# A change to a kernel

A Trainium2 kernel in Tile for eight cores. Each change is traced through the code before it is run; then its result is given, and at the end why.

## The inputs

From the reference program:

~~~python
kernel_name = 'mk_flamingo_gated_d1_seqx_r2_4315b5'
~~~

The reference program's inputs, by name, type and shape, before any split over the cores:

~~~text
x: bfloat16 [2, 2048, 512]
ctx_1024: bfloat16 [2, 154, 512]
g_xattn: bfloat16 [1]
g_ffn: bfloat16 [1]
L0_xattn_W_kv: bfloat16 [512, 1024]
L0_xattn_b_kv: bfloat16 [1024]
L0_xattn_W_o: bfloat16 [512, 512]
L0_xattn_b_o: bfloat16 [512]
L0_ffn_router_w: bfloat16 [512, 8]
L0_ffn_router_b: bfloat16 [8]
L0_ffn_w1: bfloat16 [8, 512, 2048]
L0_ffn_b1: bfloat16 [8, 2048]
L0_ffn_w2: bfloat16 [8, 2048, 512]
L0_ffn_b2: bfloat16 [8, 512]
~~~

## The kernel

This version passes the check below.

~~~python
import ml_dtypes
import numpy as np
import concourse.bass as bass
from concourse import mybir
from concourse.ap import dram_disjoint_views
BF = mybir.dt.bfloat16
F16 = mybir.dt.float16
F32 = mybir.dt.float32
I32 = mybir.dt.int32
A = mybir.AluOpType
AF = mybir.ActivationFunctionType
AX = mybir.AxisListType
RG = [list(range(8))]
ALL8 = ("core_a", "core_b", "hbm")
NT = 4
H = 16
KV = 154
KP = 160
NG = 6
K = 1024
THR = [0.0, 2.0**-12, 2.0**-9, 2.0**-7, 0.03125, 0.0625, 0.09375, 0.109375, 0.125,
       0.15625, 0.1875, 0.21875, 0.25, 0.3125, 0.375, 0.5]
TOP = 1.0625
def input_shard_spec():
    return {
        "x": ("core_a", ("core_b", "hbm"), None),
        "ctx_1024": ("core_a", None, None),
        "L0_ffn_w1": (ALL8, None, None),
        "L0_ffn_b1": (ALL8, None),
        "L0_ffn_w2": (ALL8, None, None),
        "L0_ffn_b2": (ALL8, None),
    }
def _consts():
    p = np.arange(128)
    b, s, h, f = {}, {}, {}, {}
    b["ident"] = np.eye(128)
    b["ltri"] = (p[:, None] < p[None, :]).astype(np.float64) - 1.0
    b["ones"] = np.ones((128, 128))
    r = np.arange(32)[:, None]
    s["ktb"] = np.repeat(r == np.arange(16)[None, :], KP, axis=1)
    s["ktc"] = np.repeat(r == np.arange(18)[None, :], 32, axis=1) * (r < 16)
    h["rep32"] = (p[:, None] == (p[None, :] % 32))
    h["e16"] = (p[:, None] // 8 == np.arange(16)[None, :])
    h["iotav"] = np.tile(np.repeat(np.arange(32.0), 32), (128, 1))
    h["val"] = np.arange(32)[None, :] * 128.0 + p[:, None] - 2048.0
    f["ident"] = np.eye(128)
    f["q4"] = (p[:, None] // 32 == np.arange(4)[None, :])
    thr = np.array(THR)
    f["thr0"] = thr[p // 8][:, None]
    f["kp"] = (p // 8)[:, None]
    f["dlo"] = np.tile(np.diff(thr, prepend=0.0), (128, 1))
    wid = np.append(np.diff(thr), TOP - thr[-1]) / 16.0
    f["dw"] = np.tile(np.diff(wid, prepend=0.0), (128, 1))
    packs = []
    for parts, dt in ((b, ml_dtypes.bfloat16), (s, ml_dtypes.bfloat16), (h, np.float16), (f, np.float32)):
        off, o = {}, 0
        for k, v in parts.items():
            off[k] = (o, v.shape[1])
            o += v.shape[1]
        packs.append((np.concatenate([np.asarray(v, np.float64) for v in parts.values()], axis=1).astype(dt), off))
    return packs
def kernel(tc, ins, outs):
    nc = tc.nc
    x, ctx, out = ins["x"], ins["ctx_1024"], outs[0]
    wkv, bkv = ins["L0_xattn_W_kv"], ins["L0_xattn_b_kv"]
    wo, bo = ins["L0_xattn_W_o"], ins["L0_xattn_b_o"]
    rw, rb = ins["L0_ffn_router_w"], ins["L0_ffn_router_b"]
    w1, b1 = ins["L0_ffn_w1"], ins["L0_ffn_b1"]
    w2, b2 = ins["L0_ffn_w2"], ins["L0_ffn_b2"]
    (cbd, cbo), (csd, cso), (chd, cho), (cfd, cfo) = _consts()
    cbdr = nc.inline_tensor(cbd, name="kcb")
    csdr = nc.inline_tensor(csd, name="kcs")
    chdr = nc.inline_tensor(chd, name="kch")
    cfdr = nc.inline_tensor(cfd, name="kcf")
    with tc.manual_schedule(), tc.sbuf_pool(name="sb", bufs=1) as sb, tc.sbuf_pool(name="wk", bufs=2) as wk, \
            tc.psum_pool(name="pp", bufs=1) as pp, \
            tc.tile_pool(name="dr", bufs=1, space=bass.MemoryType.DRAM) as dp:
        def ps(shape, tag, dt=F32, bufs=2):
            return pp.tile(shape, dt, name=tag, bufs=bufs)
        cx = sb.tile([128, 2, 512], BF, name="cx")
        xs = sb.tile([128, NT, 512], BF, name="xs", tag="xs")
        wkvs = sb.tile([128, 4, 1024], BF, name="wkvs", tag="wkvs")
        idb = sb.tile([128, 128], BF, name="idb")
        ktb = sb.tile([128, 16, KP], BF, name="ktb")
        ktc = sb.tile([128, NG, 96], BF, name="ktc")
        bkz = sb.tile([128, 1024], BF, name="bkz")
        boz = sb.tile([128, 512], BF, name="boz")
        b2z = sb.tile([128, 512], BF, name="b2z")
        rbz = sb.tile([128, 8], BF, name="rbz")
        gx = sb.tile([128, 2], BF, name="gx")
        zt = sb.tile([128, 1024], BF, name="zt")
        one = sb.tile([128, 160], BF, name="one")
        nc.vector.memset(bkz[:], 0)
        nc.vector.memset(zt[:], 0)
        nc.vector.memset(one[:], 1.0)
        warm = sb.tile([1, 1], F32, name="warm")
        nc.vector.memset(warm[:], 0)
        nc.vector.memset(ktb[0:96, :, :], 0)
        nc.vector.memset(ktc[0:96, :, :], 0)
        nc.gpsimd.memset(rbz[:], 0)
        nc.gpsimd.memset(boz[:], 0)
        xv = x.rearrange("b (t p) d -> p (b t) d", p=128)
        nc.sync.dma_start(out=cx[:, 0, :], in_=ctx[0, 0:128, :])
        nc.sync.dma_start(out=xs[:], in_=xv)
        for c in range(4):
            nc.sync.dma_start(out=wkvs[:, c, :], in_=wkv[128 * c:128 * c + 128, :])
        nc.scalar.dma_start(out=cx[0:26, 1, :], in_=ctx[0, 128:154, :])
        nc.scalar.dma_start(out=idb[:], in_=cbdr[:, 0:128])
        nc.scalar.dma_start(out=bkz[0:1, :], in_=bkv.rearrange("(o f) -> o f", o=1))
        nc.scalar.dma_start(out=ktb[96:128, :, :], in_=csdr[:, 0:16 * KP].rearrange("p (h k) -> p h k", k=KP))
        nc.scalar.dma_start(out=ktc[96:128, :, :], in_=csdr[:, 16 * KP:].rearrange("p (g k) -> p g k", k=96))
        nc.scalar.activation(warm[:], warm[:], AF.Exp)
        nc.gpsimd.dma_start(out=gx[:, 0:1], in_=ins["g_xattn"].rearrange("(o f) -> o f", o=1).to_broadcast([128, 1]))
        nc.gpsimd.dma_start(out=gx[:, 1:2], in_=ins["g_ffn"].rearrange("(o f) -> o f", o=1).to_broadcast([128, 1]))
        nc.gpsimd.dma_start(out=boz[0:1, :], in_=bo.rearrange("(o f) -> o f", o=1))
        nc.gpsimd.dma_start(out=rbz[0:1, :], in_=rb.rearrange("(o f) -> o f", o=1))
        wos = sb.tile([128, 4, 512], BF, name="wos")
        nc.sync.dma_start(out=wos[:], in_=wo.rearrange("(c p) n -> p c n", p=128))
        rws = sb.tile([128, 4, 8], BF, name="rws")
        with nc.allow_non_contiguous_dma(reason="small"):
            nc.sync.dma_start(out=rws[:], in_=rw.rearrange("(c p) n -> p c n", p=128))
        cf = sb.tile([128, cfd.shape[1]], F32, name="cf")
        nc.sync.dma_start(out=cf[:], in_=cfdr[:, :])
        cb = sb.tile([128, 256], BF, name="cb")
        nc.sync.dma_start(out=cb[:], in_=cbdr[:, 128:384])
        ch = sb.tile([128, chd.shape[1]], F16, name="ch")
        nc.sync.dma_start(out=ch[:], in_=chdr[:, :])
        b1r = sb.tile([16, 128], BF, name="b1r")
        nc.sync.dma_start(out=b1r[:], in_=b1[0].rearrange("(c p) -> c p", p=128))
        nc.gpsimd.memset(b2z[:], 0)
        nc.sync.dma_start(out=b2z[0:1, :], in_=b2[:, :])
        w1s = sb.tile([128, 4, 2048], BF, name="w1s", tag="w1s")
        nc.sync.dma_start(out=w1s[:], in_=w1[0].rearrange("(c p) n -> p c n", p=128))
        w2s = sb.tile([128, 16, 512], BF, name="w2s")
        nc.sync.dma_start(out=w2s[:], in_=w2[0].rearrange("(c p) n -> p c n", p=128))
        ybuf = [dp.tile([4096, 256], BF, name=f"ybuf{h}") for h in range(2)]
        xall = dp.tile([4096, 512], BF, name="xall")
        for h in range(2):
            for q in range(4):
                nc.sync.dma_start(out=ybuf[h][1024 * q:1024 * q + 1024, :].rearrange("(a p e) d -> p a (e d)", p=128, a=2),
                                  in_=zt[:].unsqueeze(1).to_broadcast([128, 2, 1024]))
        ltri, ones = cb[:, 0:128], cb[:, 128:256]
        def cH(k, rows=128):
            o, n = cho[k]
            return ch[0:rows, o:o + n]
        def c32(k, rows=128):
            o, n = cfo[k]
            return cf[0:rows, o:o + n]
        half = sb.tile([128, 1], F32, name="half")
        mrow = [sb.tile([128, 128], BF, name=f"mrow{i}") for i in range(2)]
        va0 = sb.tile([128, 16, 33], BF, name="va0")
        va1 = sb.tile([96, NG, 3, 33], BF, name="va1")
        xT = sb.tile([128, NT, NG, 128], BF, name="xT")
        nc.gpsimd.memset(half[:], -0.5)
        for m in mrow:
            nc.gpsimd.memset(m[:], 0)
        nc.gpsimd.memset(va0[:, :, 32:33], 1.0)
        nc.gpsimd.memset(va1[:], 0)
        for j in range(3):
            nc.gpsimd.memset(va1[32 * j:32 * j + 26, :, j, 32:33], 1.0)
        def ln_stats(src, name):
            st = wk.tile([128, 6], F32, name=name + "st")
            nc.vector.bn_stats(out=st[:], in_=src)
            mv = wk.tile([128, 2], F32, name=name + "mv")
            nc.vector.bn_aggr(out=mv[:], in_=st[:])
            rs = wk.tile([128, 1], F32, name=name + "rs")
            ve = wk.tile([128, 1], F32, name=name + "ve")
            nc.vector.tensor_scalar(out=ve[:], in0=mv[:, 1:2], scalar1=1e-5, scalar2=None, op0=A.add)
            nc.gpsimd.tensor_tensor(out=rs[:], in0=ve[:], in1=half[:], op=A.pow)
            return mv, rs
        def ln_apply(dst, src, mv, rs):
            nc.vector.tensor_scalar(out=dst, in0=src, scalar1=mv[:, 0:1], scalar2=rs[:, 0:1],
                                    op0=A.subtract, op1=A.mult)
        live = {}
        xn1 = sb.tile([128, NT, 96 * NG], BF, name="xn1")
        nc.gpsimd.memset(xn1[:, :, 512:], 0)
        def ln1(i):
            ln_apply(xn1[:, i, 0:512], xs[:, i, :], *live["l1", i])
        def ln1_stats(i):
            live["l1", i] = ln_stats(xs[:, i, :], f"l1{i}")
        def ln1_rows(i):
            t = ps([96, NG, 128], "tp", BF)
            for g in range(NG):
                nc.tensor.transpose(t[:, g, :], xn1[:, i, 96 * g:96 * g + 96], idb[:])
            nc.scalar.copy(xT[0:96, i, :, :], t[:])
        def spin(n):
            wp = ps([128, 512], "wo", bufs=1)
            for k in range(n):
                nc.tensor.matmul(wp[:], zt[:, 0:128], zt[:, 0:512], start=True, stop=True)
        spin(6)
        tg = sb.tile([128, 2], F32, name="tg")
        nc.scalar.activation(tg[:], gx[:], AF.Tanh)
        wk4 = wkvs[:].rearrange("p c (h t d) -> p c h t d", h=16, t=2)
        bk4 = bkz[:].rearrange("p (h t d) -> p h t d", h=16, t=2)
        wks = sb.tile([128, 4, 16, 32], BF, name="wks", tag="wks")
        bks = sb.tile([128, 16, 32], BF, name="bks")
        cxT = sb.tile([128, 4, KP], BF, name="cxT")
        cxr = sb.tile([128, 4, 3, 32], BF, name="cxr")
        tcx = ps([128, 4, KP], "st", BF)
        for c in range(4):
            nc.tensor.transpose(tcx[:, c, 0:128], cx[:, 0, 128 * c:128 * c + 128], idb[:])
            nc.tensor.transpose(tcx[:, c, 128:154], cx[0:26, 1, 128 * c:128 * c + 128], idb[0:26, 0:26])
        nc.scalar.copy(cxT[:, :, 0:KV], tcx[:, :, 0:KV])
        nc.scalar.copy(cxT[:, :, KV:KP], tcx[:, :, 0:KP - KV])
        ln1_stats(0)
        nc.vector.tensor_copy(cxr[:], cxT[:, :, 128:160].unsqueeze(2).to_broadcast([128, 4, 3, 32]))
        nc.vector.tensor_copy(bks[:], bk4[:, :, 0, :])
        ln1_stats(1)
        bop = ps([128, 512], "st")
        nc.tensor.matmul(bop[:], one[:, 0:128], boz[:], start=True, stop=True)
        bog = sb.tile([128, 512], F32, name="bog")
        nc.scalar.mul(bog[:], bop[:], tg[:, 0:1])
        spin(6)
        ln1(0)
        ln1_rows(0)
        nc.vector.tensor_copy(wks[:, 0], wk4[:, 0, :, 0, :])
        nc.vector.tensor_copy(wks[:, 1], wk4[:, 1, :, 0, :])
        ln1(1)
        ln1_rows(1)
        nc.vector.tensor_copy(wks[:, 2], wk4[:, 2, :, 0, :])
        nc.vector.tensor_copy(wks[:, 3], wk4[:, 3, :, 0, :])
        x1 = sb.tile([128, NT, 512], F32, name="x1")
        def pre_residual(i):
            nc.gpsimd.tensor_tensor(out=x1[:, i, :], in0=xs[:, i, :], in1=bog[:], op=A.add)
        spin(2)
        wkf, bkf = wks[:].rearrange("p c h d -> p c (h d)"), bks[:].rearrange("p h d -> p (h d)")
        isq = float(1.0 / np.sqrt(32.0))
        for q in range(2):
            kp = ps([96, 3, KP], "mx")
            for gg in range(3):
                g = 3 * q + gg
                w = 96 if g < 5 else 32
                for c in range(4):
                    nc.tensor.matmul(kp[0:w, gg, :], wkf[:, c, 96 * g:96 * g + w], cxT[:, c, :], start=c == 0, stop=False)
                nc.tensor.matmul(kp[0:w, gg, :], bkf[:, 96 * g:96 * g + w], one[:], start=False, stop=True)
            for j in range(3):
                r = slice(32 * j, 32 * j + 32)
                n = 3 if q == 0 or j == 0 else 2
                h0 = 9 * q + j
                dst = ktb[r, h0:min(16, h0 + 3 * n):3, :]
                if q == 1:
                    nc.vector.tensor_scalar(out=dst, in0=kp[r, 0:n, :], scalar1=isq, scalar2=None, op0=A.mult)
                else:
                    nc.scalar.mul(dst, kp[r, 0:n, :], isq)
        vp = ps([128, 512], "st")
        for c in range(4):
            nc.tensor.matmul(vp[:], cxT[:, c, 0:128], wk4[:, c, :, 1, :], start=c == 0, stop=False)
        nc.tensor.matmul(vp[:], one[:, 0:128], bk4[:, :, 1, :], start=False, stop=True)
        vr = ps([96, 512], "st")
        for c in range(4):
            nc.tensor.matmul(vr[:], cxr[:, c].rearrange("p r k -> p (r k)"), wk4[:, c, :, 1, :], start=c == 0, stop=False)
        nc.tensor.matmul(vr[:], one[:, 0:96], bk4[:, :, 1, :], start=False, stop=True)
        nc.scalar.copy(va0[:, :, 0:32], vp[:].rearrange("p (h d) -> p h d", d=32))
        vr3 = vr[:].rearrange("p (h d) -> p h d", d=32)
        for j in range(3):
            r = slice(32 * j, 32 * j + 26)
            n = 6 if j == 0 else 5
            nc.scalar.copy(va1[r, 0:n, j, 0:32], vr3[r, j:min(16, j + 3 * n):3, :])
        for j in range(3):
            r = slice(32 * j, 32 * j + 32)
            n = 6 if j == 0 else 5
            nc.gpsimd.tensor_copy(ktc[r, 0:n, 32 * j:32 * j + 32], ktb[r, j:min(16, j + 3 * n):3, 128:160])
        xn2 = sb.tile([128, NT, 512], BF, name="xn2")
        scx = sb.tile([128, NT, 16, 8], F32, name="scx")
        def max_mm(i, g):
            n = 3 if g < 5 else 1
            mx = ps([128, 512], "mx")
            nc.tensor.matmul(mx[:, 0:n * KV].rearrange("p (h k) -> p h k", k=KV), xT[0:96, i, g, :],
                             ktb[0:96, 3 * g:3 * g + n, 0:KV], start=True, stop=True)
            live["mx", i, g] = mx
        def max_red(i, g):
            n = 3 if g < 5 else 1
            nc.vector.tensor_reduce(mrow[i % 2][:, 96 + 3 * g:96 + 3 * g + n],
                                    live["mx", i, g][:, 0:n * KV].rearrange("p (h k) -> p h k", k=KV),
                                    axis=AX.X, op=A.max, negate=True)
        def max_rows(i):
            mt = ps([128, 128], "tp", BF)
            nc.tensor.transpose(mt[:], mrow[i % 2][:], idb[:])
            nc.scalar.copy(xT[96:128, i, :, :], mt[96:128, :].unsqueeze(1).to_broadcast([32, NG, 128]))
        def exp_mm(i, k):
            if k < 2:
                g0, n = ((0, 4), (4, 2))[k]
                st = ps([96, 4, 128], "st")
                for g in range(g0, g0 + n):
                    nc.tensor.matmul(st[:, g - g0, :], ktc[:, g, :], xT[:, i, g, :], start=True, stop=True)
            else:
                st = ps([128, 4, 128], "st")
                for j in range(4):
                    h = 4 * (k - 2) + j
                    nc.tensor.matmul(st[:, j, :], ktb[:, h, 0:128], xT[:, i, h // 3, :], start=True, stop=True)
            live["st", i, k] = st
        def exp_act(i, k):
            if k == 0:
                live["a0", i] = wk.tile([128, 16, 128], BF, name="a0")
                live["a1", i] = wk.tile([96, NG, 128], BF, name="a1")
            st = live["st", i, k]
            if k < 2:
                g0, n = ((0, 4), (4, 2))[k]
                nc.scalar.activation(live["a1", i][:, g0:g0 + n, :], st[:, 0:n, :], AF.Exp)
            else:
                nc.scalar.activation(live["a0", i][:, 4 * (k - 2):4 * (k - 2) + 4, :], st[:], AF.Exp)
        def values(i, b):
            a0, a1 = live["a0", i], live["a1", i]
            av = ps([128, 8, 33], "av", bufs=1)
            first = True
            for g in range(NG):
                lo, hi = max(3 * g, 8 * b), min(3 * g + 3, 8 * b + 8, 16)
                if lo < hi:
                    nc.tensor.matmul(av[:, lo - 8 * b:hi - 8 * b, :], a1[:, g, :], va1[:, g, lo - 3 * g:hi - 3 * g, :],
                                     start=first, stop=False, skip_group_check=True)
                    first = False
            for hh in range(8):
                h = 8 * b + hh
                nc.tensor.matmul(av[:, hh, :], a0[:, h, :], va0[:, h, :], start=False, stop=True, skip_group_check=True)
            live["av", i] = av
        def denominators(i, b):
            rd = wk.tile([128, 8], F32, name="rd")
            nc.vector.reciprocal(rd[:], live["av", i][:, :, 32])
            live["rd", i] = rd
        def normalise(i, b):
            if b == 0:
                live["an", i] = wk.tile([128, 512], BF, name="an")
            nc.vector.scalar_tensor_tensor(
                out=live["an", i][:, 256 * b:256 * b + 256].rearrange("p (h d) -> p h d", d=32),
                in0=live["av", i][:, :, 0:32], scalar=tg[:, 0:1],
                in1=live["rd", i][:].unsqueeze(2).to_broadcast([128, 8, 32]), op0=A.mult, op1=A.mult)
        def an_rows(i):
            t = ps([128, 4, 128], "tp", BF)
            for c in range(4):
                nc.tensor.transpose(t[:, c, :], live["an", i][:, 128 * c:128 * c + 128], idb[:])
            live["anT", i] = wk.tile([128, 4, 128], BF, name="anT")
            nc.scalar.copy(live["anT", i][:], t[:])
        def project(i):
            xp = ps([128, 512], "wo", bufs=1)
            for c in range(4):
                nc.tensor.matmul(xp[:], live["anT", i][:, c, :], wos[:, c, :], start=c == 0, stop=c == 3)
            live["xp", i] = xp
        def residual(i):
            sm = wk.tile([128, 1], F32, name="sm")
            nc.vector.scalar_tensor_tensor(out=x1[:, i, :], in0=live["xp", i][:], scalar=1.0, in1=x1[:, i, :],
                                           op0=A.mult, op1=A.add, accum_out=sm[:])
            live["sm", i] = sm
        def mean2(i):
            nmean = wk.tile([128, 1], F32, name="nmean")
            nc.vector.tensor_scalar(out=nmean[:], in0=live["sm", i][:], scalar1=-1.0 / 512, scalar2=None, op0=A.mult)
            live["nm", i] = nmean
        def var2(i):
            sq = wk.tile([128, 512], BF, name="sq", bufs=1)
            ss = wk.tile([128, 1], F32, name="ss")
            nc.scalar.activation(sq[:], x1[:, i, :], AF.Square, bias=live["nm", i][:, 0:1], accum_out=ss[:])
            live["ss", i] = ss
        def rstd2(i):
            ve = wk.tile([128, 1], F32, name="ve2")
            nc.vector.tensor_scalar(out=ve[:], in0=live["ss", i][:], scalar1=1.0 / 512, scalar2=1e-5, op0=A.mult, op1=A.add)
            rs = wk.tile([128, 1], F32, name="rs2")
            nc.gpsimd.tensor_tensor(out=rs[:], in0=ve[:], in1=half[:], op=A.pow)
            live["rs", i] = rs
        def send_tokens(i):
            cc.remote_dma_broadcast_einops(xall[:, :].rearrange("(r i p) f -> r i p f", r=8, i=NT)[:, i], xn2[:, i, :],
                                           remote_sem=cc.sems[i], repeat="R p f -> S R p f")
        def norm2(i):
            nc.vector.tensor_scalar(out=xn2[:, i, :], in0=x1[:, i, :], scalar1=live["nm", i][:, 0:1],
                                    scalar2=live["rs", i][:, 0:1], op0=A.add, op1=A.mult)
            if i < NT - 1:
                send_tokens(i)
        def norm2_rows(i):
            t = ps([128, 4, 128], "tp", BF)
            for c in range(4):
                nc.tensor.transpose(t[:, c, :], xn2[:, i, 128 * c:128 * c + 128], idb[:])
            live["x2T", i] = wk.tile([128, 4, 128], BF, name="x2T")
            nc.scalar.copy(live["x2T", i][:], t[:])
        def route(i):
            lg = ps([128, 8], "tp")
            for c in range(4):
                nc.tensor.matmul(lg[:], live["x2T", i][:, c, :], rws[:, c, :], start=c == 0, stop=False)
            nc.tensor.matmul(lg[:], one[:, 0:128], rbz[:], start=False, stop=True)
            live["lg", i] = lg
        def route_exp(i):
            nm = wk.tile([128, 1], F32, name="nm")
            nc.vector.tensor_reduce(nm[:], live["lg", i][:], axis=AX.X, op=A.max, negate=True)
            live["ex", i], live["se", i] = wk.tile([128, 8], F32, name="ex"), wk.tile([128, 1], F32, name="se")
            nc.scalar.activation(live["ex", i][:], live["lg", i][:], AF.Exp, bias=nm[:, 0:1], accum_out=live["se", i][:])
        def route_recip(i):
            se = live["se", i]
            nc.vector.reciprocal(se[:], se[:])
        def route_scores(i):
            nc.vector.tensor_scalar(out=scx[:, i], in0=live["ex", i][:].unsqueeze(1).to_broadcast([128, 16, 8]),
                                    scalar1=live["se", i][:, 0:1], scalar2=None, op0=A.mult)
        PLAN = {}
        def at(slot, rank, fn, *arg):
            PLAN.setdefault(slot, []).append((rank, fn, arg))
        for k in range(6):
            at(k, 1, max_mm, k)
            at(k + 1, 3, max_red, k)
            at(k + 8, 2, exp_mm, k)
            at(k + 9, 3, exp_act, k)
        at(7, 4, max_rows)
        for b in range(2):
            at(13 + 2 * b, 4, values, b)
            at(14 + 2 * b, 0, denominators, b)
            at(14 + 2 * b, 4, normalise, b)
        at(17, 4, an_rows)
        at(18, 4, project)
        at(19, 4, residual)
        at(20, 0, mean2)
        at(20, 4, var2)
        at(21, 4, rstd2)
        at(22, 4, norm2)
        at(23, 4, norm2_rows)
        at(24, 4, route)
        at(25, 4, route_exp)
        at(26, 0, route_recip)
        at(26, 4, route_scores)
        LATE = {0: [(ln1_stats, 2), (pre_residual, 0)], 1: [(ln1, 2), (ln1_rows, 2)], 3: [(ln1_stats, 3), (pre_residual, 1)],
                4: [(ln1, 3), (ln1_rows, 3)], 7: [(pre_residual, 2)], 12: [(pre_residual, 3)]}
        vb = sb.tile([128, 512], F32, name="vb")
        scT = sb.tile([128, 512], F32, name="scT")
        with tc.collective(replica_groups=RG, shared_outs=[vb[:], xall[:, :]], sems=5) as cc:
            for slot in range(6 * NT + 21):
                todo = [(rank, i, fn, arg) for i in range(NT) for rank, fn, arg in PLAN.get(slot - 6 * i, [])]
                todo += [(3.5, i, fn, ()) for fn, i in LATE.get(slot, [])]
                for rank, i, fn, arg in sorted(todo, key=lambda e: (e[0], e[1])):
                    fn(i, *arg)
            scp = ps([128, 512], "st")
            for i in range(NT):
                nc.tensor.transpose(scp[:, 128 * i:128 * i + 128], scx[:, i].rearrange("p t e -> p (t e)"), c32("ident"))
            nc.vector.tensor_copy(scT[:], scp[:])
            nv = cc.remote_dma_broadcast_einops(vb[:], scT[:], remote_sem=cc.sems[4],
                                                rearrange="R (t S) f -> S (t R) f", sizes={"t": 16, "S": 8})
            send_tokens(NT - 1)
            cc.wait_inc(cc.sems[4], nv, acquire=[vb[:]])
            for i in range(NT):
                cc.wait_inc(cc.sems[i], 16, acquire=[xall[:, :].rearrange("(r i p) f -> r i p f", r=8, i=NT)[:, i]])
        bp = ps([128, 16], "tp", BF)
        nc.tensor.transpose(bp[:], b1r[:], idb[0:16, 0:16])
        b1f = sb.tile([128, 16], F32, name="b1f")
        nc.scalar.copy(b1f[:], bp[:])
        b2p = ps([128, 512], "wo", bufs=1)
        nc.tensor.matmul(b2p[:], one[:, 0:128], b2z[:], start=True, stop=True)
        b2b = sb.tile([128, 512], BF, name="b2b")
        nc.scalar.copy(b2b[:], b2p[:])
        vtp = ps([128, 4, 8], "tp")
        for i in range(NT):
            nc.tensor.transpose(vtp[:, i, :], vb[0:8, 128 * i:128 * i + 128], c32("ident", 8)[:, 0:8])
        vT = sb.tile([128, 8, 4], F32, name="vT")
        nc.scalar.copy(vT[:], vtp[:].rearrange("p i r -> p r i"))
        junk = sb.tile([128, 512], BF, name="junk")
        thr = c32("thr0")
        lo = u = None
        NPASS = 4
        for it in range(NPASS):
            cnt = sb.tile([128, 1], F16, name=f"cnt{it}")
            nc.vector.tensor_scalar(out=junk[:], in0=vb[:], scalar1=thr, scalar2=None, op0=A.is_ge,
                                    op1=A.add, accum_out=cnt[:])
            cp = ps([128, 16], "tp")
            nc.tensor.matmul(cp[:], cnt[:].to_broadcast([128, 128]), cH("e16"), start=True, stop=True)
            ind = sb.tile([128, 16], F32, name=f"ind{it}")
            nlo = sb.tile([128, 1], F32, name=f"lo{it}")
            if it == 0:
                nu = sb.tile([128, 1], F32, name=f"u{it}")
                nc.vector.scalar_tensor_tensor(out=ind[:], in0=cp[:], scalar=float(K), in1=c32("dlo"),
                                               op0=A.is_ge, op1=A.mult, accum_out=nlo[:])
                nc.vector.scalar_tensor_tensor(out=ind[:], in0=cp[:], scalar=float(K), in1=c32("dw"),
                                               op0=A.is_ge, op1=A.mult, accum_out=nu[:])
            else:
                nm1 = sb.tile([128, 1], F32, name=f"nm{it}")
                nc.vector.tensor_scalar(out=ind[:], in0=cp[:], scalar1=float(K), scalar2=-1.0, op0=A.is_ge,
                                        op1=A.add, accum_out=nm1[:])
                nc.vector.scalar_tensor_tensor(out=nlo[:], in0=nm1[:], scalar=u[:, 0:1], in1=lo[:],
                                               op0=A.mult, op1=A.add)
                nu = sb.tile([128, 1], F32, name=f"u{it}")
                if it < NPASS - 1:
                    nc.vector.tensor_scalar(out=nu[:], in0=u[:], scalar1=1.0 / 16, scalar2=None, op0=A.mult)
                else:
                    nu = u
            lo, u = nlo, nu
            if it < NPASS - 1:
                nthr = sb.tile([128, 1], F32, name=f"thr{it}")
                nc.vector.scalar_tensor_tensor(out=nthr[:], in0=c32("kp"), scalar=u[:, 0:1], in1=lo[:],
                                               op0=A.mult, op1=A.add)
                thr = nthr[:, 0:1]
        hi = sb.tile([128, 1], F32, name="hi")
        nc.vector.tensor_tensor(out=hi[:], in0=lo[:], in1=u[:], op=A.add)
        vTf = vT[:].rearrange("p r i -> p (r i)")
        msk = sb.tile([128, 64], BF, name="msk")
        nc.vector.tensor_scalar(out=msk[:, 0:32], in0=vTf, scalar1=hi[:, 0:1], scalar2=None, op0=A.is_ge)
        nc.vector.scalar_tensor_tensor(out=msk[:, 32:64], in0=vTf, scalar=lo[:, 0:1], in1=msk[:, 0:32],
                                       op0=A.is_ge, op1=A.subtract)
        cum = ps([128, 64], "tp")
        nc.tensor.matmul(cum[:], ltri, msk[:], start=True, stop=True)
        tot = ps([128, 64], "tp")
        nc.tensor.matmul(tot[:], ones, msk[:], start=True, stop=True)
        inc = sb.tile([128, 64], F32, name="inc")
        nc.vector.tensor_tensor_scan(out=inc[:], data0=ones[:, 0:64], data1=tot[:], initial=1.0,
                                     op0=A.mult, op1=A.add)
        pos = sb.tile([128, 64], F32, name="pos")
        nc.vector.tensor_tensor(out=pos[:], in0=cum[:], in1=inc[:], op=A.add)
        nc.vector.tensor_tensor(out=pos[:], in0=pos[:], in1=msk[:], op=A.mult)
        slot = sb.tile([128, 32], F32, name="slot")
        nc.vector.tensor_tensor(out=slot[:], in0=pos[:, 0:32], in1=pos[:, 32:64], op=A.add)
        shi = sb.tile([128, 32], F32, name="shi")
        nc.vector.tensor_scalar(out=shi[:], in0=slot[:], scalar1=-16.5, scalar2=1.0 / 32, op0=A.add, op1=A.mult)
        nc.vector.tensor_scalar(out=shi[:], in0=shi[:], scalar1=12582912.0, scalar2=12582912.0,
                                op0=A.add, op1=A.subtract)
        slo = sb.tile([128, 32], F32, name="slo")
        nc.vector.scalar_tensor_tensor(out=slo[:], in0=shi[:], scalar=-32.0, in1=slot[:], op0=A.mult, op1=A.add)
        sl16 = sb.tile([128, 32], F16, name="sl16")
        nc.vector.tensor_scalar(out=sl16[:], in0=slo[:], scalar1=-1.0, scalar2=None, op0=A.add)
        sh16 = sb.tile([128, 32], F16, name="sh16")
        nc.vector.tensor_copy(sh16[:], shi[:])
        ohl = sb.tile([128, 32, 32], F16, name="ohl")
        ohh = sb.tile([128, 32, 32], F16, name="ohh")
        ohv = sb.tile([128, 32, 32], F16, name="ohv")
        iov = cH("iotav").rearrange("p (v c) -> p v c", c=32)
        nc.vector.tensor_tensor(out=ohh[:], in0=iov, in1=sh16[:].unsqueeze(1).to_broadcast([128, 32, 32]), op=A.is_equal)
        nc.vector.tensor_tensor(out=ohv[:], in0=ohh[:], in1=cH("val").unsqueeze(1).to_broadcast([128, 32, 32]), op=A.mult)
        nc.vector.tensor_tensor(out=ohl[:], in0=iov, in1=sl16[:].unsqueeze(1).to_broadcast([128, 32, 32]), op=A.is_equal)
        zp = ps([32, 32], "tp")
        for c in range(32):
            nc.tensor.matmul(zp[:], ohl[:, :, c], ohv[:, :, c], start=c == 0, stop=c == 31)
        zs = sb.tile([32, 32], F16, name="zs")
        nc.vector.tensor_copy(zs[:], zp[:])
        ep = ps([128, 8, 4], "tp")
        nc.tensor.matmul(ep[:].rearrange("p g q -> p (g q)"), cH("rep32", 32), zs[:], start=True, stop=True)
        em = sb.tile([128, 8, 4], F32, name="em")
        nc.vector.tensor_tensor(out=em[:], in0=ep[:], in1=c32("q4").unsqueeze(1).to_broadcast([128, 8, 4]), op=A.mult)
        es = sb.tile([128, 8], F32, name="es")
        nc.vector.tensor_reduce(es[:], em[:], axis=AX.X, op=A.add)
        idx = sb.tile([128, 8], I32, name="idx")
        nc.vector.tensor_scalar(out=idx[:], in0=es[:], scalar1=2048.0, scalar2=None, op0=A.add)
        xe = sb.tile([128, 4, K], BF, name="xe", tag="wkvs")
        xg = [sb.tile([128, 4, 512], BF, name=f"xg{q}", tag=("xs", "wks")[q]) for q in range(2)]
        for g in range(8):
            nc.gpsimd.indirect_dma_start(out=xg[g // 4][:, g % 4, :], out_offset=None, in_=xall[:, :],
                                         in_offset=bass.IndirectOffsetOnAxis(ap=idx[:, g:g + 1], axis=0))
        scg = sb.tile([128, NT, 8], F32, name="scg")
        nc.gpsimd.tensor_scalar(out=scg[:], in0=scx[:, :, 0, :], scalar1=tg[:, 1:2], scalar2=None, op0=A.mult)
        dg = sb.tile([128, NT, 8, 128], BF, name="dg")
        for i in range(NT):
            for e in range(8):
                nc.gpsimd.tensor_scalar(out=dg[:, i, e, :], in0=idb[:], scalar1=scg[:, i, e:e + 1],
                                        scalar2=None, op0=A.mult)
        def token_rows(g):
            t = ps([128, 4, 128], "tp", BF)
            for c in range(4):
                nc.tensor.transpose(t[:, c, :], xg[g // 4][:, g % 4, 128 * c:128 * c + 128], idb[:])
            nc.vector.tensor_copy(xe[:, :, 128 * g:128 * g + 128], t[:])
        hT = sb.tile([128, 16, K], BF, name="hT")
        rot = [0]
        def bank():
            rot[0] += 1
            return ps([128, 256], ("mx", "st")[rot[0] % 2])
        token_rows(0)
        token_rows(1)
        for s in range(4):
            for f in range(16):
                if s < 3 and f in (7, 15):
                    token_rows(2 * s + 2 + f // 8)
                hp = bank()
                for c in range(4):
                    nc.tensor.matmul(hp[:], w1s[:, c, 128 * f:128 * f + 128], xe[:, c, 256 * s:256 * s + 256],
                                     start=c == 0, stop=c == 3)
                dst = hT[:, f, 256 * s:256 * s + 256]
                if f % 2 == 0:
                    nc.scalar.activation(dst, hp[:], AF.Relu, bias=b1f[:, f:f + 1])
                else:
                    nc.vector.tensor_scalar(out=dst, in0=hp[:], scalar1=b1f[:, f:f + 1], scalar2=0.0,
                                            op0=A.add, op1=A.max)
        for h in range(2):
            scat = []
            for g in range(8):
                op = bank()
                for f in range(16):
                    nc.tensor.matmul(op[:], hT[:, f, 128 * g:128 * g + 128], w2s[:, f, 256 * h:256 * h + 256],
                                     start=f == 0, stop=f == 15)
                eo = wk.tile([128, 256], BF, name="eo", bufs=8)
                nc.vector.tensor_tensor(out=eo[:], in0=op[:], in1=b2b[:, 256 * h:256 * h + 256], op=A.add)
                si = nc.gpsimd.indirect_dma_start(out=ybuf[h][:, :], out_offset=bass.IndirectOffsetOnAxis(ap=idx[:, g:g + 1], axis=0),
                                             in_=eo[:], in_offset=None)
                tc.declare_no_dep(si.ins, group=f"sc{h}", reason="scatter rows are unique")
                tc.add_to_no_dep_group(f"sc{h}", si.ins)
                scat.append(si.ins.name)
            yin = sb.tile([128, 8, 4, 256], BF, name="yin")
            with tc.collective(replica_groups=RG, shared_outs=[yin[:]], sems=1) as cc:
                n = cc.remote_dma_broadcast_einops(yin[:], ybuf[h][:, :], remote_sem=cc.sems[0],
                                                   rearrange="R (S i p) f -> S p R i f", sizes={"i": 4, "p": 128, "S": 8})
                for nm_ in scat:
                    tc.add_manual_dep(cc.last_trigger.ins, nm_,
                                      mybir.DependencyInfo(mybir.DependencyClass.Sync, mybir.DependencyReason.DATA),
                                      reason="all scatters before the exchange")
                cc.wait_inc(cc.sems[0], n, acquire=[yin[:]])
            fin = sb.tile([128, NT, 256], BF, name=f"fin{h}")
            for i in range(NT):
                cpz = ps([128, 256], "tp")
                for e in range(8):
                    nc.tensor.matmul(cpz[:], dg[:, i, e, :], yin[:, e, i, :], start=e == 0, stop=e == 7)
                nc.vector.tensor_tensor(out=fin[:, i, :], in0=cpz[:], in1=x1[:, i, 256 * h:256 * h + 256], op=A.add)
            full = sb.tile([128, 8, NT, 256], BF, name="full", tag="w1s")
            with tc.collective(replica_groups=RG, shared_outs=[full[:]], sems=1) as cc:
                n = cc.remote_dma_broadcast_einops(full[:], fin[:], remote_sem=cc.sems[0],
                                                   repeat="R p i f -> S p R i f")
                cc.wait_inc(cc.sems[0], n, acquire=[full[:]])
            ov = out.rearrange("b s d -> (b s) d").rearrange("(r p) d -> p r d", p=128)
            nc.sync.dma_start(out=ov[:, :, 256 * h:256 * h + 256], in_=full[:].rearrange("p r i f -> p (r i) f"))
~~~

## The check

Each version is built for the chip and then run in the instruction-level simulator with its race detector on. The run must end, and the outputs must be finite and agree with the reference within bounds. A version can fail by a data race, a semaphore race, a deadlock, NaN or inf, wrong values, a read of memory that it has not written, or a refusal by the build. The simulator fills memory that was never written with NaN and refuses most reads of bytes that still belong to an earlier tile. Tile gives a tile its slot at its first write; tiles of one tag take their slots in the order in which the code first writes them, while other ready work may be reordered; a deadlock over slots is found when the kernel is built. The race detector takes semaphore waits and drains, with what follows from them, as order. Queue order serves between TensorE's matmuls and transposes, except in the row-tile case below; on another engine it does not order a compute instruction's write after an earlier compute instruction's read, whatever the distance. It also counts as data races, when nothing orders them, two engines on one PSUM bank and 32-partition quadrant, reads included; two matmuls from different row tiles of one tiling mode into one bank and quadrant; and two Pool instructions in which different Q7 cores both read or both write the same 16 partitions, the cores being counted from each operand's start partition. A wait on an engine's compute instruction covers its earlier compute instructions. Most reads of SBUF or PSUM bytes last written under another tensor's name are refused, padding included.

## Change 1, to the kernel above

~~~diff
--- before.py
+++ after.py
@@ -2,7 +2,7 @@
 import numpy as np
 import concourse.bass as bass
 from concourse import mybir
-from concourse.ap import dram_disjoint_views
+from concourse.libnrt import PhysicalAddress, get_dma_mask_from_physical, logical_to_physical_core_id
 BF = mybir.dt.bfloat16
 F16 = mybir.dt.float16
 F32 = mybir.dt.float32
@@ -21,6 +21,13 @@
 THR = [0.0, 2.0**-12, 2.0**-9, 2.0**-7, 0.03125, 0.0625, 0.09375, 0.109375, 0.125,
        0.15625, 0.1875, 0.21875, 0.25, 0.3125, 0.375, 0.5]
 TOP = 1.0625
+def _rank0_route(arm):
+    base = arm.logical - arm.logical % 8
+    home = logical_to_physical_core_id(base, arm.node_id_4)
+    pa = PhysicalAddress.from_phys(home, node_id=arm.node_id_4)
+    def mask(rank):
+        return get_dma_mask_from_physical(logical_to_physical_core_id(base + rank, arm.node_id_4), home)
+    return arm.logical % 8, pa, mask
 def input_shard_spec():
     return {
         "x": ("core_a", ("core_b", "hbm"), None),
@@ -83,7 +90,7 @@
         idb = sb.tile([128, 128], BF, name="idb")
         ktb = sb.tile([128, 16, KP], BF, name="ktb")
         ktc = sb.tile([128, NG, 96], BF, name="ktc")
-        bkz = sb.tile([128, 1024], BF, name="bkz")
+        bkz = sb.tile([128, 1024], BF, name="bkz", tag="bkz")
         boz = sb.tile([128, 512], BF, name="boz")
         b2z = sb.tile([128, 512], BF, name="b2z")
         rbz = sb.tile([128, 8], BF, name="rbz")
@@ -133,12 +140,11 @@
         nc.sync.dma_start(out=w1s[:], in_=w1[0].rearrange("(c p) n -> p c n", p=128))
         w2s = sb.tile([128, 16, 512], BF, name="w2s")
         nc.sync.dma_start(out=w2s[:], in_=w2[0].rearrange("(c p) n -> p c n", p=128))
-        ybuf = [dp.tile([4096, 256], BF, name=f"ybuf{h}") for h in range(2)]
+        ybuf = [dp.tile([4096, 128], BF, name=f"ybuf{h}") for h in range(4)]
         xall = dp.tile([4096, 512], BF, name="xall")
-        for h in range(2):
-            for q in range(4):
-                nc.sync.dma_start(out=ybuf[h][1024 * q:1024 * q + 1024, :].rearrange("(a p e) d -> p a (e d)", p=128, a=2),
-                                  in_=zt[:].unsqueeze(1).to_broadcast([128, 2, 1024]))
+        for h in range(4):
+            nc.sync.dma_start(out=ybuf[h][:, :].rearrange("(a p e) d -> p a (e d)", p=128, a=4),
+                              in_=zt[:].unsqueeze(1).to_broadcast([128, 4, 1024]))
         ltri, ones = cb[:, 0:128], cb[:, 128:256]
         def cH(k, rows=128):
             o, n = cho[k]
@@ -208,7 +214,7 @@
         ln1_stats(1)
         bop = ps([128, 512], "st")
         nc.tensor.matmul(bop[:], one[:, 0:128], boz[:], start=True, stop=True)
-        bog = sb.tile([128, 512], F32, name="bog")
+        bog = sb.tile([128, 512], F32, name="bog", tag="bog")
         nc.scalar.mul(bog[:], bop[:], tg[:, 0:1])
         spin(6)
         ln1(0)
@@ -545,7 +551,7 @@
             for c in range(4):
                 nc.tensor.transpose(t[:, c, :], xg[g // 4][:, g % 4, 128 * c:128 * c + 128], idb[:])
             nc.vector.tensor_copy(xe[:, :, 128 * g:128 * g + 128], t[:])
-        hT = sb.tile([128, 16, K], BF, name="hT")
+        hT = sb.tile([128, 16, K], BF, name="hT", tag="hT")
         rot = [0]
         def bank():
             rot[0] += 1
@@ -566,39 +572,73 @@
                 else:
                     nc.vector.tensor_scalar(out=dst, in0=hp[:], scalar1=b1f[:, f:f + 1], scalar2=0.0,
                                             op0=A.add, op1=A.max)
-        for h in range(2):
-            scat = []
-            for g in range(8):
-                op = bank()
-                for f in range(16):
-                    nc.tensor.matmul(op[:], hT[:, f, 128 * g:128 * g + 128], w2s[:, f, 256 * h:256 * h + 256],
-                                     start=f == 0, stop=f == 15)
-                eo = wk.tile([128, 256], BF, name="eo", bufs=8)
-                nc.vector.tensor_tensor(out=eo[:], in0=op[:], in1=b2b[:, 256 * h:256 * h + 256], op=A.add)
-                si = nc.gpsimd.indirect_dma_start(out=ybuf[h][:, :], out_offset=bass.IndirectOffsetOnAxis(ap=idx[:, g:g + 1], axis=0),
-                                             in_=eo[:], in_offset=None)
-                tc.declare_no_dep(si.ins, group=f"sc{h}", reason="scatter rows are unique")
-                tc.add_to_no_dep_group(f"sc{h}", si.ins)
-                scat.append(si.ins.name)
-            yin = sb.tile([128, 8, 4, 256], BF, name="yin")
-            with tc.collective(replica_groups=RG, shared_outs=[yin[:]], sems=1) as cc:
-                n = cc.remote_dma_broadcast_einops(yin[:], ybuf[h][:, :], remote_sem=cc.sems[0],
-                                                   rearrange="R (S i p) f -> S p R i f", sizes={"i": 4, "p": 128, "S": 8})
-                for nm_ in scat:
-                    tc.add_manual_dep(cc.last_trigger.ins, nm_,
-                                      mybir.DependencyInfo(mybir.DependencyClass.Sync, mybir.DependencyReason.DATA),
-                                      reason="all scatters before the exchange")
-                cc.wait_inc(cc.sems[0], n, acquire=[yin[:]])
-            fin = sb.tile([128, NT, 256], BF, name=f"fin{h}")
+        finp = [sb.tile([128, NT, 128], BF, name=f"fin{h}") for h in range(2)] + [sb.tile([128, NT, 256], BF, name="fin2", tag="bog")]
+        yin = [sb.tile([128, 2, 8, NT, 128], BF, name="yin0"), sb.tile([128, 2, 8, NT, 128], BF, name="yin1", tag="w1s")]
+        full = [sb.tile([128, 8, NT, 128], BF, name="full0", tag="wkvs"), sb.tile([128, 8, NT, 128], BF, name="full1", tag="full1")]
+        acc = sb.tile([128, NT, 128], F32, name="acc", tag="bkz")
+        ov = out.rearrange("b s d -> (b s) d").rearrange("(r p) d -> p r d", p=128)
+        scat = [[] for _ in range(4)]
+        def l2(h, g):
+            op = ps([128, 128], ("mx", "st")[g % 2])
+            for f in range(16):
+                nc.tensor.matmul(op[:], hT[:, f, 128 * g:128 * g + 128], w2s[:, f, 128 * h:128 * h + 128],
+                                 start=f == 0, stop=f == 15)
+            eo = wk.tile([128, 128], BF, name="eo", bufs=8)
+            nc.vector.tensor_tensor(out=eo[:], in0=op[:], in1=b2b[:, 128 * h:128 * h + 128], op=A.add)
+            si = nc.gpsimd.indirect_dma_start(out=ybuf[h][:, :], out_offset=bass.IndirectOffsetOnAxis(ap=idx[:, g:g + 1], axis=0),
+                                              in_=eo[:], in_offset=None)
+            tc.declare_no_dep(si.ins, group=f"sc{h}", reason="scatter rows are unique")
+            tc.add_to_no_dep_group(f"sc{h}", si.ins)
+            scat[h].append(si.ins.name)
+        def exchange(cc, h, sem):
+            y = yin[h // 2][:, h % 2]
+            n = cc.remote_dma_broadcast_einops(y, ybuf[h][:, :], remote_sem=sem,
+                                               rearrange="R (S i p) f -> S p R i f", sizes={"i": NT, "p": 128, "S": 8})
+            for nm_ in scat[h]:
+                tc.add_manual_dep(cc.last_trigger.ins, nm_,
+                                  mybir.DependencyInfo(mybir.DependencyClass.Sync, mybir.DependencyReason.DATA),
+                                  reason="all scatters before the exchange")
+            cc.wait_inc(sem, n, acquire=[y])
+        def combine_dve(h, e):
             for i in range(NT):
-                cpz = ps([128, 256], "tp")
+                nc.vector.scalar_tensor_tensor(
+                    out=finp[h][:, i, :] if e == 7 else acc[:, i, :], in0=yin[h // 2][:, h % 2, e, i, :],
+                    scalar=scg[:, i, e:e + 1], in1=x1[:, i, 128 * h:128 * h + 128] if e == 0 else acc[:, i, :],
+                    op0=A.mult, op1=A.add)
+        def combine_pe(h, dst):
+            for i in range(NT):
+                cpz = ps([128, 128], "tp")
                 for e in range(8):
-                    nc.tensor.matmul(cpz[:], dg[:, i, e, :], yin[:, e, i, :], start=e == 0, stop=e == 7)
-                nc.vector.tensor_tensor(out=fin[:, i, :], in0=cpz[:], in1=x1[:, i, 256 * h:256 * h + 256], op=A.add)
-            full = sb.tile([128, 8, NT, 256], BF, name="full", tag="w1s")
-            with tc.collective(replica_groups=RG, shared_outs=[full[:]], sems=1) as cc:
-                n = cc.remote_dma_broadcast_einops(full[:], fin[:], remote_sem=cc.sems[0],
-                                                   repeat="R p i f -> S p R i f")
-                cc.wait_inc(cc.sems[0], n, acquire=[full[:]])
-            ov = out.rearrange("b s d -> (b s) d").rearrange("(r p) d -> p r d", p=128)
-            nc.sync.dma_start(out=ov[:, :, 256 * h:256 * h + 256], in_=full[:].rearrange("p r i f -> p (r i) f"))
+                    nc.tensor.matmul(cpz[:], dg[:, i, e, :], yin[h // 2][:, h % 2, e, i, :], start=e == 0, stop=e == 7)
+                nc.vector.tensor_tensor(out=dst[:, i, :], in0=cpz[:], in1=x1[:, i, 128 * h:128 * h + 128], op=A.add)
+        def send_home(cc, dst, src, sem):
+            for arm in tc.SwitchCoreId([mybir.EngineType.Pool], n=512):
+                rank, pa, mask = _rank0_route(arm)
+                cc.remote_dma(dst[:, rank], src[:], remote_sem=sem, pid=pa.pnc, routing_id=pa.rid,
+                              dma_engine_mask=mask(rank))
+                if rank == 0:
+                    cc.wait_inc(sem, sum(mask(r).bit_count() for r in range(8)), acquire=[dst[:]])
+        def store(src, lo, hi):
+            for arm in tc.SwitchCoreId([mybir.EngineType.SP], n=512):
+                if arm.logical % 8 == 0:
+                    nc.sync.dma_start(out=ov[:, :, lo:hi], in_=src[:].rearrange("p r i f -> p (r i) f"))
+        with tc.collective(replica_groups=RG, shared_outs=[yin[0][:], yin[1][:], full[0][:], full[1][:]], sems=5) as cc:
+            for h in range(4):
+                for g in range(8):
+                    l2(h, g)
+                    if h > 0 and g == 2:
+                        exchange(cc, h - 1, cc.sems[h - 1])
+                    if h >= 2:
+                        combine_dve(h - 2, g)
+                    if h == 3 and g == 1:
+                        send_home(cc, full[0], finp[0], cc.sems[3])
+                        store(full[0], 0, 128)
+            combine_pe(2, finp[2][:, :, 0:128])
+            send_home(cc, full[1], finp[1], cc.sems[4])
+        fl = sb.tile([128, 8, NT, 256], BF, name="fl", tag="hT")
+        with tc.collective(replica_groups=RG, shared_outs=[yin[1][:], fl[:]], sems=2) as cc:
+            exchange(cc, 3, cc.sems[0])
+            store(full[1], 128, 256)
+            combine_pe(3, finp[2][:, :, 128:256])
+            send_home(cc, fl, finp[2], cc.sems[1])
+        store(fl, 256, 512)
~~~

### Trace

1. Hunks in order.
 - Import swap; new `_rank0_route`.
 - `bkz` and `bog` get explicit tags.
 - `ybuf` becomes four DRAM tiles `[4096, 128]`, with one zero fill each.
 - `hT` gets a tag.
 - The tail is rewritten. Four column blocks of 128 go through `l2`; `exchange` fills `yin[h // 2][:, h % 2]`. `combine_dve` serves blocks 0 and 1 through `acc`, and `combine_pe` serves 2 and 3.
 - `send_home` sends to rank 0 only, and `store` writes `out` on rank 0 only. Two collectives have 5 and 2 semaphores.

2. Names. `dram_disjoint_views` has no other use in the printed code. `full`, `fin` and `yin` are used only in the rewritten tail. `mask(rank)` closes over `arm` and `base`. No dangling name remains.

3. Zero fill: is all of `ybuf[h]` covered? `(a p e) d` with a=4 and p=128 gives e=8, so `(e d)` is 1024 elements. The source `zt` broadcast is `[128, 4, 1024]`. The total is 4·128·1024 = 524288 = 4096·128, so every row is written before a scatter touches a few of them.

4. Tag sizes per partition.
 - `w1s` is 16384 B and `yin1` is 2·8·4·128·2 = 16384.
 - `wkvs` is 8192 and `full0` is 8·4·128·2 = 8192.
 - `bkz` is 2048 and `acc` is 4·128·4 = 2048.
 - `bog` is 2048 and `fin2` is 4·256·2 = 2048.
 - `hT` is 32768 and `fl` is 16384.
 No tag grows.

5. Space is near the limit, so it is summed, with small tiles rounded to 32 B.
 - `cx` through `one`: 27392.
 - `warm`, `wos`, `rws`, `cf`, `cb`, `ch`, `b1r`: to 35424.
 - `w1s` and `w2s`: to 68192.
 - `half`, `mrow`, `va0`, `va1`, `xT`, `xn1`, `tg`: to 81792.
 - `wks`, `bks`, `cxT`, `cxr`, `bog`, `x1`, `xn2`, `scx`, `vb`, `scT`: to 109440.
 - Selection tiles including the three one-hots, plus `scg`: to about 120192.
 - `dg` 8192 and `hT` 32768: to 161152. `yin0` 16384: 177536. `fin0` and `fin1` 2048: 179584. `full1` 8192: 187776.
 - `wk`: layer-norm statistics 1024; a0 8192, a1 3072, an, anT and x2T 6144, `sq` 1024, eight `eo` 2048, small tiles about 576. The total is about 209856.
 The Trainium skill's SBUF page gives about 208 KiB usable, which is 212992 B. About 3 KiB remain, so it fits, though not by much.

6. PSUM: `st`, `mx` and `tp` hold two banks each, `av` and `wo` one each, eight in all. `l2` uses `[128, 128]` in `mx`/`st`, and `combine_pe` uses `tp`. No new tag appears. Each bank is one tile, so a matmul and its DVE reader are tied by that tile.

7. Do the combines read received data?
 - h=0: only `l2`.
 - h=1, g=2: `exchange(0)` writes `yin0[:, 0]` and waits.
 - h=2, g=0: `combine_dve(0, 0)` reads that half. At g=2 `exchange(1)` writes `yin0[:, 1]`, which is disjoint from the half being read.
 - h=3, g=0: `combine_dve(1, 0)` reads the half acquired one round earlier. At g=2 `exchange(2)` writes `yin1[:, 0]`.
 - After the loop: `combine_pe(2)` reads it.
 - Block 3 is exchanged in the second collective, before `combine_pe(3)`.
 Every read follows its `acquire=[y]`.

8. `acc`: e=0 takes `in1=x1` and writes `acc`; e=1 to 6 update it in place with identical access patterns; e=7 reads `acc` and writes `finp[h]`. For h=1 the e=0 write follows the h=0 reads, and Tile tracks that hazard. `acc` is first written under its own name in the former `bkz` slot, whose last readers are the early bias matmuls and `bks`. The scalar is `scg[:, i, e:e + 1]`, a `[128, 1]` operand in F32, and all SBUF inputs start at partition 0. The operation is legal on VectorE.

9. Does `send_home(cc, full[0], finp[0], ...)` precede a producer? `finp[0]` is complete at h=2, g=7, and the send is at h=3, g=1. `finp[1]` is complete at h=3, g=7 and is sent after the loop. `finp[2]` is filled as 0:128 and then 128:256 before its send. All three are written first.

10. Scatter ordering: with the scatters in `sc{h}` declared independent, could the exchange read stale rows? `scat[h]` holds eight names, and each becomes a Sync dependency of `cc.last_trigger.ins` inside `exchange`, straight after its own broadcast. No other remote call intervenes. For h=3 the names come from the earlier collective, already traced. The `ybuf` blocks are separate tiles, so h+1 scatters do not touch the source being read.

11. Queue cycle: `exchange(h-1)` waits after `l2(h, 2)`. It needs the peers' h-1 scatters, all issued earlier on every core, and the order is the same on every core. `eo` with 8 slots needs scatters from eight positions back; at g=2 these are h-1 scatters preceding the wait. No cycle forms. At `send_home(full[0])` rank 0 waits for seven others plus itself, and all of them pass `exchange(0)` and `exchange(1)` without needing anything further from rank 0. That also closes.

12. Semaphores: sems 0–2 take exchanges 0–2, sem 3 takes the first send and sem 4 the second. Each has one wait for the whole total. For a send, rank 0 waits for `sum(mask(r).bit_count() ...)`, the same masks that each sender passes as `dma_engine_mask`, so the count equals the increments if every chosen engine posts one. The Trainium skill's DMA page says each participating engine posts a +1. The passing code's 16 for eight senders of a token block likewise implies two per sender. On the other ranks sems 3 and 4 receive nothing from the sends.

13. Second collective: can a peer write `yin1` or `fl` too early? Both are in `shared_outs`, so readiness depends on their local use. `yin1[:, 0]` is read by `combine_pe(2)`, and `hT` by the `l2(3, g)` matmuls; both are traced before it. If a semaphore number recurs, rank 0 becomes ready only after its own sem 3 and 4 waits. The other ranks' pending sends target rank 0 alone.

14. `store(full[0])`: the SP read follows the Pool arm that acquires `full[0]`, and only on rank 0, where both arms are taken. `full[1]` is acquired in the first collective and stored in the second. `fl` is stored after its collective. The column ranges 0:128, 128:256 and 256:512 cover 512 without overlap, with `(r i)` = 32 rows of 128 tokens in rank order.

15. Does an unwritten `out` on ranks 1–7 matter? The previous version wrote it everywhere. The printed check speaks of outputs agreeing and does not say which core's copy is read. The route is built entirely around rank 0, so the output is consistent there. This stays an open point, as do the internals of `SwitchCoreId` with `n=512`, `from_phys` and the mask call, whose definitions are not printed.

16. Weighing: data order, semaphores, slots and banks close. The riskiest new access is rank 0's read of `full` after seven remote writers. It is closed by `cc.wait_inc(sem, sum(mask(r).bit_count() for r in range(8)), acquire=[dst[:]])`. The remaining doubt is the tight space and the rank-0-only output. The forecast is a pass.

Verdict before the run: it passes the check (chance of passing: 70 in 100).

### Result

The version passed the check.

## Why change 1 passed

A near version read memory that it had not written, or went out of bounds:

~~~text
concourse.bass_interp.WorkerFailure: Worker process crashed during simulation: 2 (exit code 1), 3 (exit code 1), 5 (exit code 1), 6 (exit code 1), 7 (exit code 1)
Worker 2 raised RuntimeError: Attempt to read data for sbuf tensor full0_1554 (id: 178) accessed memory that's potentially conflicting with
- xe_1054 (line 537, id: 167)
(The other workers' errors are in this exception's `raised`, and on stderr.)
~~~

From that version to this one:

~~~diff
--- before.py
+++ after.py
@@ -619,4 +619,8 @@
                 if rank == 0:
                     cc.wait_inc(sem, sum(mask(r).bit_count() for r in range(8)), acquire=[dst[:]])
+        def store(src, lo, hi):
+            for arm in tc.SwitchCoreId([mybir.EngineType.SP], n=512):
+                if arm.logical % 8 == 0:
+                    nc.sync.dma_start(out=ov[:, :, lo:hi], in_=src[:].rearrange("p r i f -> p (r i) f"))
         with tc.collective(replica_groups=RG, shared_outs=[yin[0][:], yin[1][:], full[0][:], full[1][:]], sems=5) as cc:
             for h in range(4):
@@ -629,5 +633,5 @@
                     if h == 3 and g == 1:
                         send_home(cc, full[0], finp[0], cc.sems[3])
-                        nc.sync.dma_start(out=ov[:, :, 0:128], in_=full[0][:].rearrange("p r i f -> p (r i) f"))
+                        store(full[0], 0, 128)
             combine_pe(2, finp[2][:, :, 0:128])
             send_home(cc, full[1], finp[1], cc.sems[4])
@@ -635,6 +639,6 @@
         with tc.collective(replica_groups=RG, shared_outs=[yin[1][:], fl[:]], sems=2) as cc:
             exchange(cc, 3, cc.sems[0])
-            nc.sync.dma_start(out=ov[:, :, 128:256], in_=full[1][:].rearrange("p r i f -> p (r i) f"))
+            store(full[1], 128, 256)
             combine_pe(3, finp[2][:, :, 128:256])
             send_home(cc, fl, finp[2], cc.sems[1])
-        nc.sync.dma_start(out=ov[:, :, 256:512], in_=fl[:].rearrange("p r i f -> p (r i) f"))
+        store(fl, 256, 512)
~~~

The riskiest place is the read of `full`. On cores other than rank 0 nothing ever fills `full[0]`, `full[1]` or `fl`: every `send_home` uses a `pa` built from rank 0's core, and only `if rank == 0:` announces a count. After the join of the arms the other ranks' counts are padded up to rank 0's, so a read of `full` there is not held back and meets bytes that nobody filled.

`full[0]` takes tag `wkvs`, whose bytes last belonged to `xe`. In the near version the store was a bare `nc.sync.dma_start(out=ov[:, :, 0:128], in_=full[0][:]...)` on every core. Workers 2, 3, 5, 6 and 7 crashed, and worker 2 names `full0` as conflicting with `xe`: its core read bytes that still belonged to the earlier tile.

The printed difference is `store`, which puts that DMA behind `if arm.logical % 8 == 0:`. Only rank 0 reads `full`. There the Pool arm's `cc.wait_inc(sem, sum(mask(r).bit_count() for r in range(8)), acquire=[dst[:]])` declares the count, and rank 0's later read of `dst` waits for it. The same `store` guards `full[1]` and `fl`.

The deciding rule, that most reads of bytes last written under another tensor's name are refused, comes from the check and the message. In the kernel before the change, `repeat="R p i f -> S p R i f"` filled `full` on all eight cores, so an unguarded store was sound there.

On a chip. No chip run of this version is shown, and a pass in the simulator leaves that open.

The trace in hindsight. The forecast was right. Step 14 decided it: the store happens only on rank 0, where the data was acquired. Step 11 is false in treating the announcement as a blocking wait: "these are h-1 scatters preceding the wait" and "rank 0 waits for seven others". `cc.wait_inc` holds no engine by default; later accesses to the acquired buffers wait. Step 7 ("and waits") makes the same slip. The conclusion of no cycle stands. Step 5's space total is approximate, not recounted here to the byte; the build settles that it fits. Step 15's doubts, output only on rank 0 and the unprinted route helpers, are settled for this check by the pass. Step 12's equality of mask bits and increments rested partly on a guess that every chosen engine posts one; the pass agrees.

To carry over. When an all-core broadcast into a buffer becomes a send to one core, check that every read of that buffer is confined to the receiving core, above all where its tag reuses an older tile's slot.
